# A change to a kernel

A Trainium2 kernel in raw Bass for eight cores. Each change is traced through the code before it is run; then its result is given, and at the end why.

## The kernel

This version passes the check below. Parts that the changes do not touch are left out, as marked.

~~~python
from contextlib import ExitStack
import concourse.bass as bass
from concourse import mybir
F32 = mybir.dt.float32
F32R = mybir.dt.float32r
ALU = mybir.AluOpType
ACT = mybir.ActivationFunctionType
X_AXIS = mybir.AxisListType.X
P = 128
CORES = 8
ALL_BATCHES, C, T = 16, 256, 512
BATCHES = ALL_BATCHES // CORES
HEADS, KC = 16, 16
SCALE = float(KC) ** -0.5
E, R, D = 8, 64, 512
EPS = 1e-5
CH = C // P
DCH = D // P
QUADS = HEADS // 4
PIECES = T // P
STEPS = QUADS * PIECES
LAG = 6
UNITS = 4 * STEPS
S1_BANKS = 3
# ... lines 25 to 31 stand in the diff
SPARE = 3
NORM = 14
QUAD_NORM = [0, 3, 7, 10]
ROUTE = 10
BLOCKS = T // 32
V_ROW = 3 * (KC + 1) + 32
BANK_TURNS = {
    "side": [("q1", 0), ("k1", 1), ("v0", 1), ("v1", 1), ("out0", 0), ("out1", 0), ("x_turn0", 0), ("x_turn1", 0),
# ... lines 40 to 49 stand in the diff
PE_AT = {
# ... lines 51 to 70 stand in the diff
}
def s1_slot(unit):
    return unit + max(0, (unit - 2) // TURN_EVERY)
# ... lines 74 to 77 left out
def s2_places():
    places, free, last = [], [], {}
    for unit in range(BATCHES * UNITS):
        bank = unit % S2_BANKS if unit < LAST_UNITS else (unit - LAST_UNITS) % (S2_BANKS + 1)
        places.append(bank)
        free.append(last.get(bank))
        last[bank] = unit
    return places, free
S2_PLACE, S2_FREE = s2_places()
def stand_alone(eng, sem):
    eng.sem_inc(sem, 1)
def xattn_experts(nc, x, ctx_in, wq_t, wk_t, wv_t, wo_t, bq, bk, bv, bo, a_t, b_t, wr_t, br, out):
    with ExitStack() as stack:
        def sb(name, shape, dt=F32):
            return stack.enter_context(nc.sbuf_tensor(name, shape, dt))
        def bank(name):
            return stack.enter_context(nc.psum_tensor(name, [P, 512], F32))
        def sem(name):
            return stack.enter_context(nc.semaphore(name))
# ... lines 97 to 103 left out
        wo = sb("wo", [P, CH, C])
        bq_sb = sb("bq_sb", [P, CH])
        bk_sb = sb("bk_sb", [P, CH])
        bv_sb = sb("bv_sb", [P, C])
        bo_sb = sb("bo_sb", [P, CH])
        a_parts = split("a", [P, DCH, E * R])
# ... lines 110 to 116 stand in the diff
        ctx = [sb(f"ctx{b}", [P, CH, T]) for b in range(BATCHES)]
        xn = [sb(f"xn{b}", [P, CH, T]) for b in range(BATCHES)]
        q_hi = sb("q_hi", [P, CH, T], F32R)
        q_lo = sb("q_lo", [P, CH, T], F32R)
        k_hi = sb("k_hi", [P, CH, T], F32R)
# ... lines 122 to 134 left out
        x2 = [part[:, :, :].bitcast(F32) for part in (q_hi, k_hi)]
        xn2 = hidden = sb("row_tiles", [P, CH, T])
        y_out = sb("y_out", [P, CH, T])
        xn2_t_parts = hidden_t_parts = split("turned_rows", [P, CH, DCH, P])
# ... lines 139 to 142 left out
        minus_mean1 = sb("minus_mean1", [P, CH])
        shift1 = sb("shift1", [P, CH])
        stats2 = sb("stats2", [P, CH, 6])
# ... lines 146 to 152 stand in the diff
        exp_logit = sb("exp_logit", [P, CH, E])
        exp_sum = sb("exp_sum", [P, CH, 1])
        weight = sb("weight", [P, CH, 1])
        is_top = sb("is_top", [P, CH, E])
        top_rank = sb("top_rank", [P, CH, E])
        best_rank = sb("best_rank", [P, CH, 1])
        chosen = sb("chosen", [P, CH, E])
        gate = sb("gate", [P, CH, E])
        s1_bank = [bank(f"s1_bank{i}") for i in range(S1_BANKS)]
        s2_bank = [bank(f"s2_bank{i}") for i in range(S2_BANKS)]
# ... lines 163 to 169 stand in the diff
        for n in range(BATCHES * QUADS - 1):
            bank_of[f"max{n}", 0] = s1_bank[turn_slot(n) % S1_BANKS]
        first_weights_in = [sem(f"{name}_in") for name in ("wk", "wq", "wv")]
# ... lines 173 to 181 left out
        passed = sem("passed")
        x_in = [[sem(f"x{b}_in{c}") for c in range(CH)] for b in range(BATCHES)]
        ctx_in_sem = [sem(f"ctx{b}_in") for b in range(BATCHES)]
        x_again_in = [sem(f"x{b}_again_in") for b in range(BATCHES)]
# ... lines 186 to 191 left out
        out_stored = [sem(f"out_stored{t}") for t in range(CH)]
        s1_ready = sem("s1_ready")
        max_done = sem("max_done")
        s2_ready = sem("s2_ready")
        exp_done = sem("exp_done")
        pv_done = sem("pv_done")
        norm_done = sem("norm_done")
# ... lines 199 to 208 left out
        out_ready = sem("out_ready")
        x2_done = sem("x2_done")
        x_turned = sem("x_turned")
# ... lines 212 to 219 stand in the diff
        hidden_t_hi_done = sem("hidden_t_hi_done")
        hidden_t_lo_done = sem("hidden_t_lo_done")
        y_ready = sem("y_ready")
        y_done = sem("y_done")
# ... lines 224 to 227 left out
        stats2_done = sem("stats2_done")
# ... lines 229 to 231 left out
        route_done = sem("route_done")
        exp_logit_done = sem("exp_logit_done")
        def quad_v(q):
            return v_ones[:, q, :, 0:4 * (KC + 1)].rearrange("p s (i k) -> p s i k", k=KC + 1)
        x_view = x.rearrange("b (c p) t -> b p c t", p=P)
# ... lines 237 to 243 stand in the diff
        @block.sync
        def _(sp):
            def load_x(b):
                for c in range(CH):
                    sp.dma_start(xn[b][:, c, :], x_view[b, :, c, :]).then_inc(x_in[b][c], 16)
            def load_ctx(b):
                sp.dma_start(ctx[b][:, :, :], ctx_view[b, :, :, :]).then_inc(ctx_in_sem[b], 16)
            def stack_chunk(b, c):
                if b == 0:
                    sp.wait_ge(k_stack_set[c], 1)
                    sp.wait_ge(q_stack_set[c], 1)
                else:
                    sp.wait_ge(k_stack_set[CH], 2)
                    sp.wait_ge(q_stack_set[CH], 2)
                for name, to, parts, rows in ((f"k{c}", k_stack, (k_hi, k_hi, k_lo), (0, 2, 1)),
                                              (f"q{c}", q_stack, (q_hi, q_hi, q_lo), (0, 1, 2))):
                    sp.wait_ge(qk_hi_done, projected(name, b))
                    for n, part in zip(rows, parts):
                        if part in (k_lo, q_lo):
                            sp.wait_ge(qk_lo_done, projected(name, b))
                        sp.dma_start(to[b][n:P:4, 4 * c:4 * c + 4, :].bitcast(F32),
                                     part[:, c, :].bitcast(F32)).then_inc(stack_in[c], 16)
            def stack_max(n):
                b, q = n // QUADS, n % QUADS
                for m, done in enumerate((max_hi_done, max_lo_done)):
                    sp.wait_ge(done, n + 1)
                    to = q_stack[b][SPARE + 32 * m:P:HALF, 2 * q:2 * q + 2, :]
                    sp.dma_start(to.bitcast(F32), max_rows[:, m, :].bitcast(F32)).then_inc(max_rows_in[q], 16)
            def store(b, t):
# ... lines 273 to 278 stand in the diff
            load_x(0)
            load_ctx(0)
            sp.dma_start(wk_raw[:, :, :], wk_t).then_inc(first_weights_in[0], 16)
            sp.dma_start(wq_raw[:, :, :], wq_t).then_inc(first_weights_in[1], 16)
            load_bias(bk_sb, bk, bk_in)
            load_bias(bq_sb, bq, bq_in)
            sp.dma_start(wv[:, :, :], wv_t).then_inc(first_weights_in[2], 16)
            load_x(1)
            sp.dma_start(bv_sb[:, :], bv.partition_broadcast(P)).then_inc(bv_in, 16)
            def load_later_weights():
                for to, src in later_loads:
                    sp.dma_start(to, src).then_inc(later_weights_in, 16)
                sp.wait_ge(qk_ready, projected("q1", 0))
                sp.wait_ge(v_ready, 2)
                for half in range(2):
                    sp.dma_start(a_raw[half][:, :, :], a_t[:, 2 * half:2 * half + 2, :]).then_inc(a_in, 16)
            def load_b():
                sp.wait_ge(qk_ready, projected("q1", 1))
                sp.wait_ge(v_ready, 4)
                for half in range(2):
                    sp.dma_start(b_raw[half][:, :, :], b_t[:, 2 * half:2 * half + 2, :]).then_inc(b_in, 16)
            def load_x_again(b):
                for c in range(CH):
                    sp.wait_ge(stack_in[c], 2 * 96)
                sp.dma_start(x2[b], x_view[b, :, :, :]).then_inc(x_again_in[b], 16)
# ... lines 304 to 311 left out
            for b in range(BATCHES):
                load_x_again(b)
            stack_max(2)
# ... lines 315 to 325 stand in the diff
            nc.gpsimd.memset(v_ones[:, :, :, :], 0.0).then_inc(ident_set, 1)
            for e in range(E):
                last = nc.gpsimd.memset(rank[:, :, e:e + 1], float(E - e))
            last.then_inc(ident_set, 1)
# ... lines 330 to 333 left out
            for q in range(QUADS):
                last = nc.gpsimd.memset(quad_v(q)[:, :, :, KC:KC + 1], 1.0)
            last.then_inc(ident_set, 1)
            pool.wait_ge(ident_set, 6)
            def bias_v(b, q):
# ... lines 339 to 344 left out
                bias = bv_sb[:, 64 * q:64 * q + 64].rearrange("p (i k) -> p i k", k=KC)
# ... lines 346 to 360 left out
            def layernorm2(batch, c):
                pool.wait_ge(rstd2_done, batch * 2 + (c + 1))
                nc.gpsimd.tensor_scalar(xn2[:, c, :], x2[batch][:, c, :], mean_var2[:, c, 0:1], rstd2[:, c:c + 1],
                                        ALU.subtract, ALU.mult).then_inc(xn2_done, 1)
# ... lines 365 to 419 left out
        def _(act):
# ... lines 421 to 427 left out
            def high_part(batch, name):
                n, chunk = projected(name, batch), int(name[1])
                hi, bias = {"k": (k_hi, bk_sb), "q": (q_hi, bq_sb)}[name[0]]
# ... lines 431 to 433 left out
                nc.scalar.activation(hi[:, chunk, :], bank_of[name, batch][:, :], ACT.Identity,
                                     bias=bias[:, chunk:chunk + 1]).then_inc(qk_hi_done, 1)
                if batch:
                    nc.scalar.activation(second_qk[n - 5], bank_of[name, batch][:, :], ACT.Identity,
                                         bias=bias[:, chunk:chunk + 1]).then_inc(qk_raw_done, 1)
            def v_out(batch, half):
                act.wait_ge(v_ready, batch * 2 + (half + 1))
                if batch * 4 > 0:
                    act.wait_ge(v_ones_done, batch * 4)
                nc.scalar.copy(v_plain[:, 2 * half:2 * half + 2, :].rearrange("p s c -> p (s c)"),
                               bank_of[f"v{half}", batch][:, :]).then_inc(v_plain_done, 1)
            def max_high(n):
                act.wait_ge(max_turned, n + 1)
                if n:
                    act.wait_ge(max_rows_in[(n - 1) % QUADS], 32 * ((n - 1) // QUADS + 1))
# ... lines 449 to 461 stand in the diff
                act.wait_ge(shift1_done, 2)
                nc.scalar.activation(xn[1][:, c, :], xn[1][:, c, :], ACT.Identity, bias=shift1[:, c:c + 1],
                                     scale=rstd1[:, c:c + 1]).then_inc(xn_done, 1)
            def pair_heads(to, raw, kc):
                nc.scalar.copy(to[:, kc, :].rearrange("p (c a m) -> p c a m", c=CH, a=2),
                               raw[:, kc, :].rearrange("p (c m a) -> p c a m", c=CH, a=2)).then_inc(weights_paired, 1)
            def fill_rows(to, value, done):
                wide = to.shape[1] * T
                act.wait_ge(ident_set, 4)
                nc.scalar.activation(to.rearrange("p h t -> p (h t)"), minus_half[:, 0:1].to_broadcast([P, wide]),
                                     ACT.Copy, bias=value, scale=0.0).then_inc(done, 1)
            def split_router():
                act.wait_ge(later_weights_in, 16 * len(later_loads))
                nc.scalar.copy(wr_parts[0][:, :, :], wr_raw[:, :, :]).then_inc(weights_hi_done, 1)
# ... lines 476 to 490 stand in the diff
                    if at == ACT_AT["value_first"]:
                        v_out(0, 1)
                        fill_rows(q_stack[1][:, 4:8, :], 0.0, q_stack_set[CH])
                    for name in PROJECTIONS[1]:
                        if at == ACT_AT[name]:
# ... lines 496 to 502 left out
                    if at in ACT_AT["value_second"]:
                        v_out(1, ACT_AT["value_second"].index(at))
                    if at in ACT_AT["split_b"]:
                        split_half(b_parts, b_raw, ACT_AT["split_b"].index(at), b_in)
                    if at in ACT_AT["x_turn"]:
# ... lines 508 to 517 stand in the diff
                        exps((g - LAG) // STEPS, (g - LAG) % STEPS, i)
            fill_rows(q_stack[0][:, 0:4, :], 0.0, q_stack_set[0])
            for n, (to, raw) in enumerate(((wk, wk_raw), (wq, wq_raw))):
# ... lines 521 to 531 left out
            fill_rows(q_stack[1][:, 0:4, :], 0.0, q_stack_set[CH])
            for g in range(STEPS_ALL + LAG + 1):
# ... lines 534 to 542 stand in the diff
            def set_keys(c):
                nc.vector.memset(k_stack[0][:, 4 * c:4 * c + 4, :].bitcast(F32), 1.0).then_inc(k_stack_set[c], 1)
            def row_max(batch, q, piece, i):
                unit = batch * UNITS + 16 * q + 4 * piece + i
                dve.wait_ge(s1_ready, unit + 1)
                nc.vector.tensor_reduce(neg_max[:, q, i % 2, PIECES * (i // 2) + piece:PIECES * (i // 2) + piece + 1],
                                        s1_bank[s1_slot(unit) % S1_BANKS][:, :], X_AXIS, ALU.max,
                                        negate=True).then_inc(max_done, 1)
# ... lines 551 to 554 left out
            def low_part(name):
                chunk = int(name[1])
                hi, lo, bias = {"k": (k_hi, k_lo, bk_sb), "q": (q_hi, q_lo, bq_sb)}[name[0]]
# ... lines 558 to 584 left out
            def turned_low(batch, parts, name, t, need_sem, need, done):
                dve.wait_ge(need_sem, need)
                hi, lo = (part[:, t, :, :].rearrange("p d r -> p (d r)") for part in parts)
                nc.vector.tensor_tensor(lo, bank_of[f"{name}{t}", batch][:, :], hi, ALU.subtract).then_inc(done, 1)
            def statistics(c, source, stats, done):
                nc.vector.bn_stats(stats[:, c, :], source[:, c, :]).then_inc(done, 1)
            def mean_variance(batch, c, stats, mean_var, done, need):
                dve.wait_ge(done, batch * 4 + need)
                stand_alone(dve, passed)
                nc.vector.bn_aggr(mean_var[:, c, :], stats[:, c, :]).then_inc(done, 1)
# ... lines 595 to 603 left out
            def residual(batch, c):
                dve.wait_ge(out_ready, batch * 2 + (c + 1))
                dve.wait_ge(later_weights_in, 16 * len(later_loads))
                dve.wait_ge(x_again_in[batch], 16)
                nc.vector.scalar_tensor_tensor(
                    out=x2[batch][:, c, :], in0=bank_of[f"out{c}", batch][:, :], scalar=bo_sb[:, c:c + 1],
                    in1=x2[batch][:, c, :], op0=ALU.add, op1=ALU.add).then_inc(x2_done, 1)
            def statistics2(batch, c):
                dve.wait_ge(x2_done, batch * 2 + (c + 1))
                statistics(c, x2[batch], stats2, stats2_done)
# ... lines 614 to 659 stand in the diff
                    bank_of[f"hidden{t}", batch][:, :].rearrange("p (e r) -> p e r", e=E),
                    gate[:, t, :].unsqueeze(2).to_broadcast([P, E, R]), ALU.mult).then_inc(hidden_done, 1)
            def result(batch, t):
                dve.wait_ge(y_ready, batch * 2 + (t + 1))
                if batch > 0:
# ... lines 665 to 670 stand in the diff
                    if g < STEPS_ALL:
                        row_max(g // STEPS, g % STEPS // PIECES, g % PIECES, i)
                    if g % QUADS == 0 and 0 < g <= STEPS_ALL and i == 2:
                        max_low(g // QUADS - 1)
                    if at in DVE_AT["normalise"]:
# ... lines 676 to 682 left out
                    if at in DVE_AT["statistics2"]:
                        statistics2(0, DVE_AT["statistics2"].index(at))
                    if at in DVE_AT["aggregate2"]:
                        c = DVE_AT["aggregate2"].index(at)
                        mean_variance(0, c, stats2, mean_var2, stats2_done, 2 * c + 1)
# ... lines 688 to 706 stand in the diff
            def finish():
# ... lines 708 to 731 stand in the diff
            for c in range(CH):
                mean_variance(0, c, stats1, mean_var1, stats1_done, 2 + c)
# ... lines 734 to 748 left out
        def _(pe):
# ... lines 750 to 753 left out
            def wait_for_slot(slot):
                last = slot - S1_BANKS
# ... lines 756 to 770 left out
            def scores_less_max(batch, s, i):
# ... lines 772 to 776 left out
                unit = batch * UNITS + 4 * s + i
# ... lines 778 to 784 left out
            def probs_times_v(batch, s):
                q, piece = s // PIECES, s % PIECES
                if piece == 0:
                    pe.wait_ge(v_ones_done, batch * 4 + (q + 1))
                    last = QUAD_NORM[q - 1] if q else QUAD_NORM[QUADS - 1] - NORM
                    if batch * NORM + (last + 1) > 0:
                        pe.wait_ge(norm_done, batch * NORM + (last + 1))
                pe.wait_ge(exp_done, batch * UNITS + (4 * s + 4))
                for i in range(4):
                    last = nc.tensor.matmul(pv_bank[32 * i:32 * i + 32, :], v_ones[:, q, piece, (KC + 1) * i:(KC + 1) * i + 32],
                                            probs[:, s % 2, i, :], start=piece == 0, stop=piece == PIECES - 1)
                last.then_inc(pv_done, 1)
            bank_free = {
                ("v0", 0): (qk_lo_done, 1), ("v1", 0): (qk_lo_done, 2), ("k0", 1): (qk_lo_done, 3),
                ("k1", 1): (qk_lo_done, 4), ("q0", 1): (v_plain_done, 1), ("q1", 1): (v_plain_done, 2),
# ... lines 800 to 812 stand in the diff
            }
            def wait_for_bank(name, batch):
                if (name, batch) in bank_free:
                    pe.wait_ge(*bank_free[name, batch])
            def products(chunks):
                return [(part, other, chunk) for part, other in ((0, 0), (0, 1), (1, 0)) for chunk in range(chunks)]
            def project(name, batch, weights, source, c, kc):
                last = nc.tensor.matmul(bank_of[name, batch][:, :], weights[:, kc, P * c:P * c + P],
# ... lines 821 to 829 stand in the diff
                    pe.wait_ge(ctx_in_sem[batch], 16)
                if batch == 0:
# ... lines 832 to 840 left out
            def value(batch, half, n):
                if n == 0:
                    wait_for_bank(f"v{half}", batch)
# ... lines 844 to 846 left out
                for kc in range(CH):
                    last = nc.tensor.matmul(bank_of[f"v{half}", batch][:, C * n:C * n + C], ctx[batch][:, kc, rows],
# ... lines 849 to 851 left out
            def output(batch, c, kc):
# ... lines 853 to 856 left out
                last = nc.tensor.matmul(bank_of[f"out{c}", batch][:, :], wo[:, kc, P * c:P * c + P],
                                        heads[kc][:, :], start=kc == 0, stop=kc == 1)
                if kc == 1:
                    last.then_inc(out_ready, 1)
            def turn_max(n):
# ... lines 862 to 865 left out
                pe.wait_ge(max_done, TURN_EVERY * (n + 1))
                nc.tensor.matmul(bank_of[f"max{n}", 0][0:4 * PIECES, 0:P],
                                 neg_max[:, n % QUADS, :, :].rearrange("p a k -> p (a k)"),
                                 ident[:, :], start=True, stop=True).then_inc(max_turned, 1)
            def turn_x(batch, t):
                wait_for_bank(f"x_turn{t}", batch)
                pe.wait_ge(xn2_done, batch * 2 + (t + 1))
                for d in range(DCH):
# ... lines 874 to 896 stand in the diff
                    pe.wait_ge(weights_lo_done, 3)
                    pe.wait_ge(xn2_t_hi_done, batch * 2 + (t + 1))
                for n in range(3 * unit, 3 * unit + 3):
                    if n == 2 * DCH:
                        pe.wait_ge(xn2_t_lo_done, batch * 2 + (t + 1))
                    part, a_part, d = products(DCH)[n]
                    last = nc.tensor.matmul(bank_of[f"hidden{t}", batch][:, :], xn2_t_parts[part][:, t, d, :],
                                            a_parts[a_part][:, d, :], start=n == 0, stop=n == 11)
                if unit == 3:
                    last.then_inc(hidden_ready, 1)
            def turn_hidden(batch, t):
                wait_for_bank(f"hidden_turn{t}", batch)
                pe.wait_ge(hidden_done, batch * 2 + (t + 1))
                for d in range(DCH):
                    last = nc.tensor.transpose(bank_of[f"hidden_turn{t}", batch][:, P * d:P * d + P],
                                               hidden[:, t, P * d:P * d + P], ident[:, :])
                last.then_inc(hidden_turned, 1)
            def expert_out(batch, t, unit):
                if unit == 0:
                    wait_for_bank(f"y{t}", batch)
                    pe.wait_ge(weights_lo_done, 5)
                    pe.wait_ge(hidden_t_hi_done, batch * 2 + (t + 1))
                for n in range(2 * unit, 2 * unit + 2):
                    if n == 2 * DCH:
                        pe.wait_ge(hidden_t_lo_done, batch * 2 + (t + 1))
                    part, b_part, d = products(DCH)[n]
                    last = nc.tensor.matmul(bank_of[f"y{t}", batch][:, :], hidden_t_parts[part][:, t, d, :],
# ... lines 924 to 929 stand in the diff
                    if at == PE_AT["value_first"][n]:
                        value(0, 1, n)
# ... lines 932 to 939 left out
                for n in range(4):
                    if at == PE_AT["value_second"][n]:
                        value(1, n // 2, n % 2)
                    if at == PE_AT["out"][n]:
# ... lines 944 to 962 stand in the diff
                    for i in range(4) if in_one_run and half == 0 else range(2 * half, 2 * half + 2):
                        if g < STEPS_ALL:
                            scores_for_max(g // STEPS, g % STEPS, i)
                        if 0 <= g - LAG < STEPS_ALL and (half == 0 or not in_one_run):
                            scores_less_max((g - LAG) // STEPS, (g - LAG) % STEPS, i)
                    if half == 0 and 0 <= g - LAG - 1 < STEPS_ALL:
                        probs_times_v((g - LAG - 1) // STEPS, (g - LAG - 1) % STEPS)
                    beside(g, half)
            def finish():
# ... lines 972 to 1000 stand in the diff
                                 start=True, stop=True)
            for c in range(CH):
# ... lines 1003 to 1023 left out
    wo = a["L0_xattn_Wo"].reshape(C, CH, 2, 4, KC).transpose(3, 2, 4, 1, 0).reshape(P, CH, C)
# ... lines 1025 to 1036 left out
    for core in range(CORES):
# ... lines 1038 to 1047 left out
~~~

## The check

Each version is built for the chip and then run in the instruction-level simulator with its race detector on. The run must end, and the outputs must be finite and agree with the reference within bounds. A version can fail by a data race, a semaphore race, a deadlock, NaN or inf, wrong values, a read of memory that it has not written, or a refusal by the build. The simulator fills memory that was never written with NaN and refuses most reads of bytes that still belong to an earlier tile. The race detector takes semaphore waits and drains, with what follows from them, as order. Queue order serves between TensorE's matmuls and transposes, except in the row-tile case below; on another engine it does not order a compute instruction's write after an earlier compute instruction's read, whatever the distance. It also counts as data races, when nothing orders them, two engines on one PSUM bank and 32-partition quadrant, reads included; two matmuls from different row tiles of one tiling mode into one bank and quadrant; and two Pool instructions in which different Q7 cores both read or both write the same 16 partitions, the cores being counted from each operand's start partition. A wait on an engine's compute instruction covers its earlier compute instructions. Most reads of SBUF or PSUM bytes last written under another tensor's name are refused, padding included.

## Change 1, to the kernel above

~~~diff
--- before.py
+++ after.py
@@ -25,7 +25,6 @@
 S2_BANKS = 3
 TURN_EVERY = UNITS // QUADS
 WARM_UPS = 3
-WARM_ROWS, WARM_HIDDEN = 6, 3
 PAIRS = HEADS // 2
 HALF = P // 2
 PARTS = 3
@@ -40,10 +39,11 @@
              ("hidden0", 0), ("hidden_turn1", 0), ("y1", 0)],
     "s2_bank0": [("k0", 0), ("v0", 0), ("q0", 1), ("x_turn0", 1), ("hidden_turn0", 1)],
     "s2_bank1": [("q0", 0), ("v1", 0), ("q1", 1), ("x_turn1", 1), ("hidden_turn1", 1)],
-    "s2_bank2": [("k1", 0), ("k0", 1), ("logits", 1), ("logit_turn", 1)],
-    "s1_bank0": [("logits", 0), ("hidden1", 0), ("y0", 0), ("y0", 1)],
+    "s2_bank2": [("k1", 0), ("k0", 1), ("logits0", 1), ("y1_end", 1)],
+    "s1_bank0": [("logits0", 0), ("hidden1", 0), ("y0", 0), ("y0", 1)],
+    "pv_bank": [("logits1", 1)],
     "s1_bank1": [("max7", 0), ("out0", 1), ("hidden0", 1), ("y1", 1)],
-    "s1_bank2": [("logit_turn", 0), ("hidden_turn0", 0), ("out1", 1), ("hidden1", 1)],
+    "s1_bank2": [("logits1", 0), ("hidden_turn0", 0), ("out1", 1), ("hidden1", 1)],
 }
 PROJECTIONS = [["k0", "q0", "k1", "q1"], ["k0", "k1", "q0", "q1"]]
 STEPS_ALL = BATCHES * STEPS
@@ -51,20 +51,19 @@
     "value_first": [(0, 1), (1, 0)], "key0": [(1, 1), (2, 0)], "key1": [(2, 1), (3, 0)], "query0": [(3, 1), (4, 0)],
     "query1": [(4, 1), (5, 0)], "value_second": [(5, 1), (6, 1), (10, 1), (13, 1)],
     "out": [(24, 1), (25, 0), (26, 0), (26, 1)], "x_turn": [(28, 1), (29, 1)],
-    "expert_in0": [(30, 0), (30, 0), (31, 0), (31, 0)], "router": (31, 1), "logit_turn": (32, 0),
+    "expert_in0": [(30, 0), (30, 0), (31, 0), (31, 0)], "router": [(31, 1), (32, 0)],
     "expert_in1": [(32, 1), (32, 1), (33, 0), (33, 0)], "hidden_turn": [(33, 1), (34, 1)],
-    "expert_out0": [(35, 1), (35, 1), (36, 1), (36, 1), (37, 1), (37, 1)],
 }
 ACT_AT = {
     "value_first": (1, 0), "k0": (2, 2), "xn": [(1, 1), (1, 2)], "k1": (3, 2), "q0": (4, 3), "q1": (5, 2),
     "split_router": (5, 3), "value_second": [(7, 4), (14, 0)], "split_a": [(9, 0), (10, 0)],
-    "split_b": [(20, 1), (21, 1)], "x_turn": [(29, 0), (30, 0)], "logits": (32, 1), "logit_exp": (32, 3),
+    "split_b": [(20, 1), (21, 1)], "x_turn": [(29, 0), (30, 0)], "logit_exp": [(32, 2), (32, 4)],
     "hidden_turn": [(34, 0), (35, 0)],
 }
 DVE_AT = {
     "residual": [(25, 2), (27, 0)], "statistics2": [(25, 3), (27, 1)], "aggregate2": [(26, 1), (27, 3)],
-    "x_turn": [(29, 1), (30, 1)], "route_start": (32, 1), "route_choice": (32, 2), "gate": (32, 3),
-    "gate_hidden": [(33, 0), (34, 0)], "hidden_turn": [(34, 1), (35, 1)], "result0": (38, 0),
+    "x_turn": [(29, 1), (30, 1)], "route_start": [(32, 1), (32, 3)], "gate": [(32, 2), (32, 3)],
+    "gate_hidden": [(33, 0), (34, 0)], "hidden_turn": [(34, 1), (35, 1)],
     "turn": [(4 * n + 10, 1) for n in range(BATCHES * QUADS - 1)],
     "normalise": [(11, 1), (15, 1), (19, 1), (23, 1), (27, 2), (31, 1), (35, 1)],
     "turn_back": {(16, 3): 1, (24, 1): 3, (33, 0): 5},
@@ -110,7 +109,7 @@
         b_parts = split("b", [P, DCH, D])
         wr_raw = sb("wr_raw", [P, DCH, E])
         wr_parts = split("wr", [P, DCH, E])
-        br_sb = sb("br_sb", [E, 1])
+        br_sb = sb("br_sb", [P, E])
         ident = sb("ident", [P, P])
         rank = sb("rank", [P, CH, E])
         minus_half = sb("minus_half", [P, CH])
@@ -146,7 +145,6 @@
         mean_var2 = sb("mean_var2", [P, CH, 2])
         var_eps2 = sb("var_eps2", [P, CH])
         rstd2 = sb("rstd2", [P, CH])
-        logits_t = xn2[0:E, 0, 0:CH * P]
         logit = sb("logit", [P, CH, E])
         top = sb("top", [P, CH, 1])
         below_top = sb("below_top", [P, CH, E])
@@ -163,7 +161,7 @@
         s2_bank.append(s1_bank[1])
         pv_bank = bank("pv_bank")
         side_bank = bank("side_bank")
-        banks = {"side": side_bank}
+        banks = {"side": side_bank, "pv_bank": pv_bank}
         banks.update((f"s1_bank{n}", one) for n, one in enumerate(s1_bank))
         banks.update((f"s2_bank{n}", one) for n, one in enumerate(s2_bank[:S2_BANKS]))
         bank_of = {turn: banks[name] for name, turns in BANK_TURNS.items() for turn in turns}
@@ -212,8 +210,6 @@
         xn2_t_hi_done = sem("xn2_t_hi_done")
         xn2_t_lo_done = sem("xn2_t_lo_done")
         logits_ready = sem("logits_ready")
-        logits_t_done = sem("logits_t_done")
-        logit_turned = sem("logit_turned")
         hidden_ready = sem("hidden_ready")
         hidden_done = sem("hidden_done")
         hidden_turned = sem("hidden_turned")
@@ -237,7 +233,7 @@
         ctx_view = ctx_in.rearrange("b (c p) t -> b p c t", p=P)
         out_view = out.rearrange("b (c p) t -> b p c t", p=P)
         a_raw, b_raw = [ctx[0], xn[0]], [ctx[1], xn[1]]
-        later_loads = [(wo[:, :, :], wo_t), (bo_sb[:, :], bo), (wr_raw[:, :, :], wr_t), (br_sb[:, :], br)]
+        later_loads = [(wo[:, :, :], wo_t), (bo_sb[:, :], bo), (wr_raw[:, :, :], wr_t), (br_sb[:, :], br.rearrange("e o -> o e").partition_broadcast(P))]
         def projected(name, batch):
             return batch * 4 + PROJECTIONS[batch].index(name) + 1
         block = stack.enter_context(nc.Block())
@@ -273,6 +269,11 @@
                 sp.wait_ge(y_done, b * 2 + (t + 1))
                 stand_alone(sp, passed)
                 sp.dma_start(out_view[b, :, t, :], y_out[:, t, :]).then_inc(out_stored[t], 16)
+            def store_end(half):
+                sp.wait_ge(y_done, 4 + half)
+                stand_alone(sp, passed)
+                to = slice(T // 2 * half, T // 2 * half + T // 2)
+                sp.dma_start(out_view[1, :, 1, to], y_out[:, 1, to]).then_inc(out_stored[1], 16)
             def load_bias(to, bias, done):
                 for side, half in enumerate(bias.rearrange("(m a) c -> a m c", a=2)[a] for a in range(2)):
                     sp.dma_start(to[HALF * side:HALF * side + HALF, :], half).then_inc(done, 16)
@@ -315,11 +316,13 @@
             load_b()
             for n in range(3, BATCHES * QUADS):
                 stack_max(n)
-            for b in range(BATCHES):
-                for t in range(CH):
-                    store(b, t)
             for t in range(CH):
-                sp.wait_ge(out_stored[t], 16 * BATCHES)
+                store(0, t)
+            store(1, 0)
+            for half in range(2):
+                store_end(half)
+            sp.wait_ge(out_stored[0], 16 * BATCHES)
+            sp.wait_ge(out_stored[1], 16 * (BATCHES + 1))
         @block.gpsimd
         def _(pool):
             nc.gpsimd.memset(ident[:, :], 0.0).then_inc(ident_set, 1)
@@ -449,13 +452,13 @@
                 nc.scalar.copy(max_rows[:, 0, :], bank_of[f"max{n}", 0][0:4 * PIECES, 0:P]).then_inc(max_hi_done, 1)
             def x_turn(batch, t):
                 act.wait_ge(x_turned, batch * 2 + (t + 1))
-                if batch * 2 > 0:
-                    act.wait_ge(y_ready, batch * 2)
+                if batch > 0:
+                    act.wait_ge(y_ready, t + 1)
                 nc.scalar.copy(xn2_t_parts[0][:, t, :, :].rearrange("p d r -> p (d r)"),
                                bank_of[f"x_turn{t}", batch][:, :]).then_inc(xn2_t_hi_done, 1)
             def hidden_turn(batch, t):
                 act.wait_ge(hidden_turned, batch * 2 + (t + 1))
-                act.wait_ge(hidden_ready, batch * 2 + 2)
+                act.wait_ge(hidden_ready, batch * 2 + (t + 1))
                 nc.scalar.copy(hidden_t_parts[0][:, t, :, :].rearrange("p d r -> p (d r)"),
                                bank_of[f"hidden_turn{t}", batch][:, :]).then_inc(hidden_t_hi_done, 1)
             def layernorm1(c):
@@ -476,15 +479,9 @@
             def split_half(parts, raw, half, loaded):
                 act.wait_ge(loaded, 32)
                 nc.scalar.copy(parts[0][:, 2 * half:2 * half + 2, :], raw[half][:, :, :]).then_inc(weights_hi_done, 1)
-            def logits_out(batch):
-                act.wait_ge(logits_ready, batch + 1)
-                if batch > 0:
-                    act.wait_ge(logit_turned, batch)
-                nc.scalar.activation(logits_t[:, :], bank_of["logits", batch][0:E, 0:CH * P], ACT.Identity,
-                                     bias=br_sb[:, 0:1]).then_inc(logits_t_done, 1)
-            def logit_exp(batch):
-                act.wait_ge(route_done, batch * ROUTE + 3)
-                nc.scalar.activation(exp_logit[:, :, :], below_top[:, :, :], ACT.Exp).then_inc(exp_logit_done, 1)
+            def logit_exp(batch, t):
+                act.wait_ge(route_done, (batch * CH + t) * ROUTE + 3)
+                nc.scalar.activation(exp_logit[:, t, :], below_top[:, t, :], ACT.Exp).then_inc(exp_logit_done, 1)
             def step(g):
                 for i in range(5):
                     at = (g, i)
@@ -508,10 +505,8 @@
                         x_turn(0, ACT_AT["x_turn"].index(at))
                     if g % QUADS == 0 and 0 < g <= STEPS_ALL and i == 2:
                         max_high(g // QUADS - 1)
-                    if at == ACT_AT["logits"]:
-                        logits_out(0)
-                    if at == ACT_AT["logit_exp"]:
-                        logit_exp(0)
+                    if at in ACT_AT["logit_exp"]:
+                        logit_exp(0, ACT_AT["logit_exp"].index(at))
                     if at in ACT_AT["hidden_turn"]:
                         hidden_turn(0, ACT_AT["hidden_turn"].index(at))
                     if i < 4 and 0 <= g - LAG < STEPS_ALL:
@@ -534,9 +529,8 @@
                 step(g)
             for t in range(CH):
                 x_turn(1, t)
-            logits_out(1)
-            logit_exp(1)
             for t in range(CH):
+                logit_exp(1, t)
                 hidden_turn(1, t)
         @block.vector
         def _(dve):
@@ -614,46 +608,41 @@
             def layernorm2(batch, c):
                 dve.wait_ge(rstd2_done, batch * 2 + (c + 1))
                 scale_rows(c, xn2, x2[batch], mean_var2, rstd2, xn2_done)
-            def route_start(batch):
-                n = batch * ROUTE
-                wide = [P, CH, E]
-                dve.wait_ge(logit_turned, batch + 1)
-                nc.vector.tensor_copy(logit[:, :, :],
-                                      bank_of["logit_turn", batch][:, 0:CH * E].rearrange("p (t e) -> p t e", t=CH)
-                                      ).then_inc(route_done, 1)
+            def route_start(batch, t):
+                n = (batch * CH + t) * ROUTE
+                wide = [P, E]
+                dve.wait_ge(logits_ready, batch * CH + (t + 1))
+                nc.vector.tensor_tensor(logit[:, t, :], bank_of[f"logits{t}", batch][:, 0:E], br_sb[:, :],
+                                        ALU.add).then_inc(route_done, 1)
                 dve.wait_ge(route_done, n + 1)
-                nc.vector.tensor_reduce(top[:, :, :], logit[:, :, :], X_AXIS, ALU.max).then_inc(route_done, 1)
+                nc.vector.tensor_reduce(top[:, t, :], logit[:, t, :], X_AXIS, ALU.max).then_inc(route_done, 1)
                 dve.wait_ge(route_done, n + 2)
-                nc.vector.tensor_tensor(below_top[:, :, :], logit[:, :, :], top[:, :, :].to_broadcast(wide),
+                nc.vector.tensor_tensor(below_top[:, t, :], logit[:, t, :], top[:, t, :].to_broadcast(wide),
                                         ALU.subtract).then_inc(route_done, 1)
-                nc.vector.tensor_tensor(is_top[:, :, :], logit[:, :, :], top[:, :, :].to_broadcast(wide),
+                nc.vector.tensor_tensor(is_top[:, t, :], logit[:, t, :], top[:, t, :].to_broadcast(wide),
                                         ALU.is_equal).then_inc(route_done, 1)
-            def route_choice(batch):
-                n = batch * ROUTE
-                wide = [P, CH, E]
                 dve.wait_ge(route_done, n + 4)
-                nc.vector.tensor_tensor(top_rank[:, :, :], is_top[:, :, :], rank[:, :, :],
+                nc.vector.tensor_tensor(top_rank[:, t, :], is_top[:, t, :], rank[:, t, :],
                                         ALU.mult).then_inc(route_done, 1)
                 dve.wait_ge(route_done, n + 5)
-                nc.vector.tensor_reduce(best_rank[:, :, :], top_rank[:, :, :], X_AXIS,
+                nc.vector.tensor_reduce(best_rank[:, t, :], top_rank[:, t, :], X_AXIS,
                                         ALU.max).then_inc(route_done, 1)
                 dve.wait_ge(route_done, n + 6)
-                nc.vector.tensor_tensor(chosen[:, :, :], top_rank[:, :, :], best_rank[:, :, :].to_broadcast(wide),
+                nc.vector.tensor_tensor(chosen[:, t, :], top_rank[:, t, :], best_rank[:, t, :].to_broadcast(wide),
                                         ALU.is_equal).then_inc(route_done, 1)
-            def route_gate(batch):
-                n = batch * ROUTE
-                wide = [P, CH, E]
-                dve.wait_ge(exp_logit_done, batch + 1)
-                nc.vector.tensor_reduce(exp_sum[:, :, :], exp_logit[:, :, :], X_AXIS,
+            def route_gate(batch, t):
+                n = (batch * CH + t) * ROUTE
+                dve.wait_ge(exp_logit_done, batch * CH + (t + 1))
+                nc.vector.tensor_reduce(exp_sum[:, t, :], exp_logit[:, t, :], X_AXIS,
                                         ALU.add).then_inc(route_done, 1)
                 dve.wait_ge(route_done, n + 8)
-                nc.vector.reciprocal(weight[:, :, :], exp_sum[:, :, :]).then_inc(route_done, 1)
+                nc.vector.reciprocal(weight[:, t, :], exp_sum[:, t, :]).then_inc(route_done, 1)
                 dve.wait_ge(route_done, n + 9)
                 nc.vector.scalar_tensor_tensor(
-                    out=gate[:, :, :], in0=chosen[:, :, :], scalar=1.0 / R, in1=weight[:, :, :].to_broadcast(wide),
+                    out=gate[:, t, :], in0=chosen[:, t, :], scalar=1.0 / R, in1=weight[:, t, :].to_broadcast([P, E]),
                     op0=ALU.mult, op1=ALU.mult).then_inc(route_done, 1)
             def gate_hidden(batch, t):
-                dve.wait_ge(route_done, batch * ROUTE + ROUTE)
+                dve.wait_ge(route_done, (batch * CH + (t + 1)) * ROUTE)
                 dve.wait_ge(hidden_ready, batch * 2 + (t + 1))
                 nc.vector.tensor_tensor(
                     hidden[:, t, :].rearrange("p (e r) -> p e r", e=E),
@@ -665,6 +654,14 @@
                     dve.wait_ge(out_stored[t], batch * 16)
                 nc.vector.tensor_tensor(y_out[:, t, :], bank_of[f"y{t}", batch][:, :], x2[batch][:, t, :],
                                         ALU.add).then_inc(y_done, 1)
+            def result_end():
+                for half in range(2):
+                    dve.wait_ge(y_ready, 4 + half)
+                    if half == 0:
+                        dve.wait_ge(out_stored[1], 16)
+                    to = slice(T // 2 * half, T // 2 * half + T // 2)
+                    nc.vector.tensor_tensor(y_out[:, 1, to], bank_of[("y1", "y1_end")[half], 1][:, to], x2[1][:, 1, to],
+                                            ALU.add).then_inc(y_done, 1)
             def step(g):
                 for i in range(4):
                     at = (g, i)
@@ -688,19 +685,15 @@
                     if at in DVE_AT["x_turn"]:
                         t = DVE_AT["x_turn"].index(at)
                         turned_low(0, xn2_t_parts, "x_turn", t, xn2_t_hi_done, t + 1, xn2_t_lo_done)
-                    if at == DVE_AT["route_start"]:
-                        route_start(0)
-                    if at == DVE_AT["route_choice"]:
-                        route_choice(0)
-                    if at == DVE_AT["gate"]:
-                        route_gate(0)
+                    if at in DVE_AT["route_start"]:
+                        route_start(0, DVE_AT["route_start"].index(at))
+                    if at in DVE_AT["gate"]:
+                        route_gate(0, DVE_AT["gate"].index(at))
                     if at in DVE_AT["gate_hidden"]:
                         gate_hidden(0, DVE_AT["gate_hidden"].index(at))
                     if at in DVE_AT["hidden_turn"]:
                         t = DVE_AT["hidden_turn"].index(at)
                         turned_low(0, hidden_t_parts, "hidden_turn", t, hidden_t_hi_done, t + 1, hidden_t_lo_done)
-                    if at == DVE_AT["result0"]:
-                        result(0, 0)
                     if at in DVE_AT["turn"]:
                         n = DVE_AT["turn"].index(at)
                         turn_quad(n // QUADS, n % QUADS)
@@ -708,24 +701,28 @@
                 turn_quad(1, 3)
                 normalise(1, 3)
                 turn_back(1, 3)
-                for c in range(CH):
-                    residual(1, c)
-                    statistics2(1, c)
-                    mean_variance(1, c, stats2, mean_var2, stats2_done, 2 * c + 1)
-                for c in range(CH):
-                    layernorm2(1, c)
+                residual(1, 0)
+                statistics2(1, 0)
+                mean_variance(1, 0, stats2, mean_var2, stats2_done, 1)
+                residual(1, 1)
+                layernorm2(1, 0)
+                statistics2(1, 1)
+                mean_variance(1, 1, stats2, mean_var2, stats2_done, 3)
+                result(0, 0)
+                turned_low(1, xn2_t_parts, "x_turn", 0, xn2_t_hi_done, 3, xn2_t_lo_done)
+                layernorm2(1, 1)
                 result(0, 1)
+                turned_low(1, xn2_t_parts, "x_turn", 1, xn2_t_hi_done, 4, xn2_t_lo_done)
                 for t in range(CH):
-                    turned_low(1, xn2_t_parts, "x_turn", t, xn2_t_hi_done, t + 3, xn2_t_lo_done)
-                route_start(1)
-                route_choice(1)
-                route_gate(1)
-                for t in range(CH):
-                    gate_hidden(1, t)
-                for t in range(CH):
-                    turned_low(1, hidden_t_parts, "hidden_turn", t, hidden_t_hi_done, t + 3, hidden_t_lo_done)
-                for t in range(CH):
-                    result(1, t)
+                    route_start(1, t)
+                    route_gate(1, t)
+                    if t == 0:
+                        gate_hidden(1, 0)
+                turned_low(1, hidden_t_parts, "hidden_turn", 0, hidden_t_hi_done, 3, hidden_t_lo_done)
+                gate_hidden(1, 1)
+                turned_low(1, hidden_t_parts, "hidden_turn", 1, hidden_t_hi_done, 4, hidden_t_lo_done)
+                result(1, 0)
+                result_end()
             set_keys(0)
             for c in range(CH):
                 statistics1(0, c)
@@ -800,13 +797,15 @@
                 ("v0", 1): (qk_raw_done, 2), ("v1", 1): (v_plain_done, 3),
                 ("out0", 0): (v_plain_done, 4), ("out1", 0): (x2_done, 1), ("x_turn0", 0): (x2_done, 2),
                 ("x_turn1", 0): (xn2_t_lo_done, 1), ("hidden0", 0): (xn2_t_lo_done, 2),
-                ("logits", 0): (max_done, BATCHES * UNITS - 2), ("max7", 0): (max_done, BATCHES * UNITS - 1),
-                ("logit_turn", 0): (max_done, BATCHES * UNITS), ("hidden1", 0): (logits_t_done, 1),
-                ("hidden_turn0", 0): (route_done, 1), ("hidden_turn1", 0): (hidden_done, 1),
+                ("logits0", 0): (max_done, BATCHES * UNITS - 2), ("max7", 0): (max_done, BATCHES * UNITS - 1),
+                ("logits1", 0): (max_done, BATCHES * UNITS), ("hidden1", 0): (route_done, 1),
+                ("hidden_turn0", 0): (route_done, ROUTE + 1), ("hidden_turn1", 0): (hidden_done, 1),
                 ("y0", 0): (hidden_done, 2), ("y1", 0): (hidden_t_lo_done, 2),
                 ("out0", 1): (exp_done, BATCHES * UNITS), ("out1", 1): (hidden_t_lo_done, 1),
                 ("x_turn0", 1): (exp_done, BATCHES * UNITS), ("x_turn1", 1): (exp_done, BATCHES * UNITS),
-                ("logits", 1): (exp_done, BATCHES * UNITS), ("logit_turn", 1): (logits_t_done, 2),
+                ("logits0", 1): (exp_done, BATCHES * UNITS),
+                ("y1_end", 1): (route_done, (2 * CH - 1) * ROUTE),
+                ("logits1", 1): (norm_done, NORM + (QUAD_NORM[QUADS - 1] + 1)),
                 ("hidden0", 1): (x2_done, 3), ("hidden1", 1): (x2_done, 4),
                 ("hidden_turn0", 1): (xn2_t_lo_done, 3), ("hidden_turn1", 1): (xn2_t_lo_done, 4),
                 ("y0", 1): (y_done, 1), ("y1", 1): (hidden_done, 3),
@@ -821,9 +820,6 @@
                                         source[batch][:, kc, :], start=kc == 0, stop=kc == CH - 1)
                 if kc == CH - 1:
                     last.then_inc(qk_ready, 1)
-            def keep_warm(n):
-                for _ in range(n):
-                    nc.tensor.matmul(pv_bank[:, :], b_parts[0][:, 0, 0:P], a_parts[0][:, 0, :], start=True, stop=True)
             def key(batch, c, kc):
                 if kc == 0:
                     wait_for_bank(f"k{c}", batch)
@@ -874,23 +870,15 @@
                     last = nc.tensor.transpose(bank_of[f"x_turn{t}", batch][:, P * d:P * d + P],
                                                xn2[:, t, P * d:P * d + P], ident[:, :])
                 last.then_inc(x_turned, 1)
-            def router(batch):
-                wait_for_bank("logits", batch)
+            def router(batch, t):
+                wait_for_bank(f"logits{t}", batch)
                 pe.wait_ge(weights_lo_done, 1)
-                pe.wait_ge(xn2_t_lo_done, batch * 2 + 2)
+                pe.wait_ge(xn2_t_lo_done, batch * 2 + (t + 1))
                 for n in range(12):
                     part, w_part, d = products(DCH)[n]
-                    last = nc.tensor.matmul(bank_of["logits", batch][0:E, 0:CH * P], wr_parts[w_part][:, d, :],
-                                            xn2_t_parts[part][:, :, d, :], start=n == 0, stop=n == 11)
+                    last = nc.tensor.matmul(bank_of[f"logits{t}", batch][:, 0:E], xn2_t_parts[part][:, t, d, :],
+                                            wr_parts[w_part][:, d, :], start=n == 0, stop=n == 11)
                 last.then_inc(logits_ready, 1)
-            def turn_logits(batch):
-                wait_for_bank("logit_turn", batch)
-                pe.wait_ge(logits_t_done, batch + 1)
-                stand_alone(pe, passed)
-                for t in range(CH):
-                    last = nc.tensor.transpose(bank_of["logit_turn", batch][:, E * t:E * t + E],
-                                               logits_t[:, P * t:P * t + P], ident[0:E, 0:E])
-                last.then_inc(logit_turned, 1)
             def expert_in(batch, t, unit):
                 if unit == 0:
                     wait_for_bank(f"hidden{t}", batch)
@@ -924,6 +912,17 @@
                                             b_parts[b_part][:, d, :], start=n == 0, stop=n == 11)
                 if unit == 5:
                     last.then_inc(y_ready, 1)
+            def expert_out_end(half):
+                name = ("y1", "y1_end")[half]
+                wait_for_bank(name, 1)
+                if half == 0:
+                    pe.wait_ge(hidden_t_lo_done, 4)
+                to = slice(T // 2 * half, T // 2 * half + T // 2)
+                for n in range(12):
+                    part, b_part, d = products(DCH)[n]
+                    last = nc.tensor.matmul(bank_of[name, 1][:, to], hidden_t_parts[part][:, 1, d, :],
+                                            b_parts[b_part][:, d, to], start=n == 0, stop=n == 11)
+                last.then_inc(y_ready, 1)
             def beside(g, half):
                 at = (g, half)
                 for n in range(2):
@@ -944,19 +943,14 @@
                         output(0, n // 2, n % 2)
                 if at in PE_AT["x_turn"]:
                     turn_x(0, PE_AT["x_turn"].index(at))
-                if at == PE_AT["logit_turn"]:
-                    turn_logits(0)
                 for t in range(CH):
                     for unit in range(4):
                         if at == PE_AT[f"expert_in{t}"][unit]:
                             expert_in(0, t, unit)
-                if at == PE_AT["router"]:
-                    router(0)
+                if at in PE_AT["router"]:
+                    router(0, PE_AT["router"].index(at))
                 if at in PE_AT["hidden_turn"]:
                     turn_hidden(0, PE_AT["hidden_turn"].index(at))
-                for unit in range(6):
-                    if at == PE_AT["expert_out0"][unit]:
-                        expert_out(0, 0, unit)
             def step(g):
                 for half in range(2):
                     in_one_run = g >= LAST_STEPS
@@ -972,29 +966,33 @@
                 for c in range(CH):
                     output(1, c, 0)
                 for unit in range(2):
-                    expert_out(0, 1, unit)
+                    expert_out(0, 0, unit)
                 for c in range(CH):
                     output(1, c, 1)
                 for unit in range(2, 6):
+                    expert_out(0, 0, unit)
+                for unit in range(2):
                     expert_out(0, 1, unit)
-                keep_warm(WARM_ROWS)
-                for t in range(CH):
-                    turn_x(1, t)
+                turn_x(1, 0)
+                for unit in range(2, 6):
+                    expert_out(0, 1, unit)
+                expert_in(1, 0, 0)
+                turn_x(1, 1)
+                router(1, 0)
+                for unit in range(1, 4):
+                    expert_in(1, 0, unit)
+                expert_in(1, 1, 0)
+                router(1, 1)
+                turn_hidden(1, 0)
+                for unit in range(1, 4):
+                    expert_in(1, 1, unit)
                 for unit in range(3):
-                    expert_in(1, 0, unit)
-                router(1)
-                expert_in(1, 0, 3)
-                turn_logits(1)
-                for unit in range(4):
-                    expert_in(1, 1, unit)
-                keep_warm(WARM_HIDDEN)
-                turn_hidden(1, 0)
-                expert_out(1, 0, 0)
+                    expert_out(1, 0, unit)
                 turn_hidden(1, 1)
-                for unit in range(1, 6):
+                for unit in range(3, 6):
                     expert_out(1, 0, unit)
-                for unit in range(6):
-                    expert_out(1, 1, unit)
+                expert_out_end(0)
+                expert_out_end(1)
             pe.wait_ge(ident_set, 6)
             for _ in range(WARM_UPS):
                 nc.tensor.matmul(pv_bank[:, :], ident[:, :], v_ones[:, :, :, :].rearrange("p q s v -> p (q s v)")[:, 0:T],
~~~

### Trace

1. Hunks in order.
 - Warm constants leave.
 - BANK_TURNS: `logits0/1`, `y1_end`, and a `pv_bank` turn.
 - Schedules: `router`, `logit_exp`, `route_start`, `gate` become per-t lists; `expert_out0`, `result0`, `logits`, `logit_turn`, `route_choice` go.
 - `br_sb` becomes [P, E]; `logits_t` and two semaphores go.
 - `br` load is broadcast.
 - SP: `store_end`, stores reordered, final counts 32 and 48.
 - ACT: `x_turn` and `hidden_turn` wait per t; `logits_out` gone; `logit_exp` per t.
 - DVE: route functions per t, `result_end`, new finish.
 - PE: `bank_free` entries, `keep_warm` and `turn_logits` gone, router per t, `expert_out_end`, new finish.

2. Bias load. `br.rearrange("e o -> o e").partition_broadcast(P)` goes into [P, E]. The old destination `[E, 1]` shows `br` as 8 by 1, so the view is 1 by 8 with unit element step. The kernel already broadcasts `bv` into `[P, C]`; the shape of `bv` is not printed, so whether a leading 1 is kept as an extra dimension is not visible. DVE reads `br_sb` in `route_start`; `residual` earlier on DVE has `dve.wait_ge(later_weights_in, 16 * len(later_loads))`, still 64. Written before read.

3. Batch 0 banks. UNITS = 64, so 128 units in all. `s1_slot(125)` = 125 + 7 = 132, bank 0; 126 gives 133, bank 1; 127 gives 134, bank 2. `logits0` in s1_bank0 waits max_done 126, `logits1` in s1_bank2 waits 128. Each covers its bank's last score reader.
 Next, `hidden1` in s1_bank0 waits route_done 1, the PSUM read of `logits0`; `hidden_turn0` in s1_bank2 waits 11.

4. What does route_done count? Per t: logit, top, below_top, is_top (4), top_rank, best_rank, chosen (7), exp_sum, weight, gate (10). The DVE places are (32,1) start 0, (32,2) gate 0, (32,3) start 1 then gate 1. So 1-7, 8-10, 11-17, 18-20; batch 1 has n = 20 and 30. Value 11 is exactly the `logits1` read. Waits n+8 and n+9 agree with the order. `logit_exp` waits n+3 = 3, 13, 23, 33, each the `below_top` write.
 Are the small tiles safely rewritten in batch 1? Readers of `logit` and `top` are covered by the n+4 wait, of `top_rank` by n+8, of `chosen` by the n+10 wait in `gate_hidden`; `exp_logit` is rewritten after 23, past its read at 8. `gate[:, 0]` was read by `gate_hidden(0, 0)`, and the later hidden_t_hi wait follows `hidden_turned`, which follows hidden_done. Ordered.

5. Can step 32 deadlock? PE runs router 0 at (31,1) and router 1 at (32,0). They need xn2_t_lo 1 and 2 from DVE (29,1), (30,1), and max_done from row_max up to g = 31. DVE (32,1) waits logits_ready 1. ACT (32,2) waits route_done 3, DVE (32,2) waits exp_logit_done 1. DVE (32,3) needs logits_ready 2, then exp_logit_done 2 from ACT (32,4), which follows exps of units 104-107. PE issues those scores before `expert_in1` at (32,1), which itself wants only route_done 1. No arrow returns. The place of `turn_max(7)` is left out.

6. Router operands: stationary `xn2_t_parts[part][:, t, d, :]` 128 by 128, moving `wr_parts` 128 by 8, output `[:, 0:E]` with tokens on partitions. Bias therefore runs along the free axis, as `br_sb[:, :]` does. The add has one PSUM tensor and one SBUF tensor, which the Trainium skill's PSUM page allows (at most one PSUM tensor input). The reductions on `[:, t, :]` give [P, 1].

7. Turned rows are shared: `xn2_t_parts = hidden_t_parts`. `hidden_turn(0, 0)` now waits hidden_ready 1 instead of 2. It rewrites only `[:, 0]`, read by `expert_in(0, 0)` and `router(0, 0)`; router at (31,1) comes after that hidden_ready. Does something cover it? `act.wait_ge(hidden_turned, 1)` is met by PE at (33,1), after both routers. In batch 1, `turn_hidden(1, 0)` stands after `router(1, 0)` and `expert_in(1, 0, 3)`; t = 1 adds hidden_ready 4. Covered.
 `x_turn(1, t)` waits y_ready t+1, and expert_out(0,0) and (0,1) give 1 and 2, so the old rows have been read.

8. Finish on PE. output kc 0, expert_out(0,0) units 0-1 (s1_bank0, hidden_done 2), output kc 1, units 2-5 give y_ready 1; expert_out(0,1) 0-1 in side after hidden_t_lo 2. `turn_x(1, 0)` needs xn2_done 3. DVE reaches `layernorm2(1, 0)` after both residuals, without needing y_ready; it does need rstd2_done 3, whose producer is left out. Its count is per chunk (`batch * 2 + (c + 1)`), and stats2_done 5, 6, 7, 8 keeps the old order.
 Then DVE result(0,0) needs y_ready 1, already issued; turned_low needs hi 3 from ACT. PE finishes expert_out(0,1), starts expert_in(1,0), then turn_x(1,1) needs xn2_done 4, placed before result(0,1) and after turned_low 0. router(1,0) needs lo 3, router(1,1) lo 4. No circle.

9. Second half of finish. DVE: start, gate and gate_hidden for t = 0 (logits_ready 3, exp_logit 3, hidden_ready 3), start 1 (logits_ready 4), gate 1 needs exp_logit 4. ACT gives that after `hidden_turn(1, 0)`, which needs hidden_turned 3; PE issues that after `router(1, 1)` with hidden_done 3, already reached. expert_out(1,0) units 0-2 use only n < 6, before the lo wait at n = 8. `turn_hidden(1, 1)` needs hidden_done 4, which needs hidden_ready 4 and turned_low 0; all earlier. Order closes.

10. Batch 1 banks. `logits0` in s2_bank2 waits exp_done 128. `logits1` in pv_bank waits norm_done 14 + 11 = 25, the formula by which `probs_times_v` frees pv_bank for a following quad. The normalise body is left out. `y1_end` waits route_done 30, past the read at 21. `y1` in s1_bank1 waits hidden_done 3, the reader of `hidden0`. `hidden0` and `hidden1` wait x2_done 3 and 4; `y0` waits y_done 1. Interleaved accumulation groups lie in different banks.

11. Split ending. Half 0 is in s1_bank1, half 1 in s2_bank2, so DVE reads one while PE writes the other. y_ready runs 1, 2, 3, 4, 5 and y_done likewise; `result_end` and `store_end` wait 4 + half. The row buffer waits out_stored[1] 16, which only `store(0, 1)` can supply, since `store_end` needs y_done 4. Final 48 = 16 × 3. The columns cover 0:256 and 256:512.

12. xn2 and hidden share `row_tiles`. `layernorm2(1, c)` overwrites hidden(0, c) after DVE's hidden_t_hi wait at (34,1) or (35,1), which follows the PE transpose. Removing `logits_t` takes the third user away.

13. No fault is found in the printed lines. Riskiest is `logits1` in pv_bank, closed by `("logits1", 1): (norm_done, NORM + (QUAD_NORM[QUADS - 1] + 1))`. Residual doubts are the broadcast's shape and the unseen rstd2 producer. The forecast is a pass.

Verdict before the run: it passes the check (chance of passing: 84 in 100).

### Result

The version passed the check. It also gave the right result on a Trainium2 chip.

## Why change 1 passed

A near version failed with a data race:

~~~text
PsumBankConflict: PSUM bank conflict (core 0): DVE READ(s1_bank1) and the earlier PE WRITE(s1_bank1) both use PSUM bank 1, partitions 0-31, and nothing orders them: the earlier instruction is PE instruction #623 and engine DVE is only synchronized with PE instructions through #611.
Prior Instruction I-2285 :  PE Matmult out=[dt.float32@s1_bank1_set+256:[[512, 128], [1, 256]]] in=[dt.float32r@b_hi_set+1792:[[2048, 128], [1, 256]], dt.float32r@turned_rows_lo_set+896:[[1024, 128], [1, 128]]] start_tensor_calc=False stop_tensor_calc=True tile_size=(128, 128) tile_position=(0, 0)  update:S[y_ready]++1
[cut]
~~~

From that version to this one:

~~~diff
--- before.py
+++ after.py
@@ -40,5 +40,5 @@
     "s2_bank0": [("k0", 0), ("v0", 0), ("q0", 1), ("x_turn0", 1), ("hidden_turn0", 1)],
     "s2_bank1": [("q0", 0), ("v1", 0), ("q1", 1), ("x_turn1", 1), ("hidden_turn1", 1)],
-    "s2_bank2": [("k1", 0), ("k0", 1), ("logits0", 1)],
+    "s2_bank2": [("k1", 0), ("k0", 1), ("logits0", 1), ("y1_end", 1)],
     "s1_bank0": [("logits0", 0), ("hidden1", 0), ("y0", 0), ("y0", 1)],
     "pv_bank": [("logits1", 1)],
@@ -661,5 +661,5 @@
                         dve.wait_ge(out_stored[1], 16)
                     to = slice(T // 2 * half, T // 2 * half + T // 2)
-                    nc.vector.tensor_tensor(y_out[:, 1, to], bank_of["y1", 1][:, to], x2[1][:, 1, to],
+                    nc.vector.tensor_tensor(y_out[:, 1, to], bank_of[("y1", "y1_end")[half], 1][:, to], x2[1][:, 1, to],
                                             ALU.add).then_inc(y_done, 1)
             def step(g):
@@ -805,4 +805,5 @@
                 ("x_turn0", 1): (exp_done, BATCHES * UNITS), ("x_turn1", 1): (exp_done, BATCHES * UNITS),
                 ("logits0", 1): (exp_done, BATCHES * UNITS),
+                ("y1_end", 1): (route_done, (2 * CH - 1) * ROUTE),
                 ("logits1", 1): (norm_done, NORM + (QUAD_NORM[QUADS - 1] + 1)),
                 ("hidden0", 1): (x2_done, 3), ("hidden1", 1): (x2_done, 4),
@@ -913,11 +914,12 @@
                     last.then_inc(y_ready, 1)
             def expert_out_end(half):
+                name = ("y1", "y1_end")[half]
+                wait_for_bank(name, 1)
                 if half == 0:
-                    wait_for_bank("y1", 1)
                     pe.wait_ge(hidden_t_lo_done, 4)
                 to = slice(T // 2 * half, T // 2 * half + T // 2)
                 for n in range(12):
                     part, b_part, d = products(DCH)[n]
-                    last = nc.tensor.matmul(bank_of["y1", 1][:, to], hidden_t_parts[part][:, 1, d, :],
+                    last = nc.tensor.matmul(bank_of[name, 1][:, to], hidden_t_parts[part][:, 1, d, :],
                                             b_parts[b_part][:, d, to], start=n == 0, stop=n == 11)
                 last.then_inc(y_ready, 1)
~~~

The riskiest place is the split last result. `result_end` waits `dve.wait_ge(y_ready, 4 + half)`, so at half 0 DVE knows only the first 12 matmuls of `expert_out_end` and reads columns 0:256 while PE runs the other 12.

The near version put both halves in `("y1", 1)`, that is s1_bank1. Its message shows this: the PE write at offset 256 increments `y_ready` and is #623, while DVE is synchronized only through #611, exactly 12 earlier. The reader is cut off, but it is likely the half-0 `tensor_tensor`, since half 1 waits for 5. Disjoint columns do not help: the check and the Trainium skill's PSUM page both decide by bank and 32-partition quadrant, and the page measured real collisions on trn2.

Here `("y1_end", 1)` sits in s2_bank2, and `bank_of[("y1", "y1_end")[half], 1]` reads each half from its own bank. The new tenant is safe as well: `logits0` of batch 1 is read at route_done 21, and `("y1_end", 1): (route_done, (2 * CH - 1) * ROUTE)` waits for 30. `y1` itself waits hidden_done 3, the read of `hidden0` in s1_bank1.

The trace in hindsight. The forecast was right. Step 11 decided it: half 0 in s1_bank1, half 1 in s2_bank2, one read while the other is written; step 10 closed the reuse of s2_bank2 (21 before 30).

Step 5 is false in "itself wants only `route_done` 1": `expert_in` also waits weights_lo_done 3, xn2_t_hi_done 2 and, at n = 8, xn2_t_lo_done 2. The no-cycle conclusion stands, since `router(0, 1)` already waits for xn2_t_lo_done 2, which follows xn2_t_hi_done 2, and `expert_in(0, 0, 0)` at (30,0) already waits for weights_lo_done 3.

Step 1 is false in "stores reordered": the stores keep the order (0, 0), (0, 1), (1, 0), (1, 1), and only the last is split in two by `store_end`.

Steps 2, 8 and 10 left the shape of `bv`, the rstd2 producer and the normalise body open; the pass settles these for the check.

To carry over. When an output is split so that one engine evacuates the first part while TensorE still computes the second, check that the parts lie in different PSUM banks or 32-partition quadrants, since disjoint columns of one bank and quadrant still conflict, and that the second part's wait covers the previous reader of its bank.
